# A change to a kernel

A Trainium2 kernel in Tile for eight cores. Each change is traced through the code before it is run; then its result is given, and at the end why.

## The inputs

From the reference program:

~~~python
kernel_name = 'mk_recurrent_d1_jaxref_r4_818ee7'
_drawn_inputs = setup_float32
def setup_float32(seed: int=0):
    np.random.seed(seed)
    _w = jnp.asarray
    def _L0_attn_setup():
        import jax, jax.numpy as jnp
        import numpy as np
        THETA_BASE = 10000.0
        def _rope_tables(head_dim, seq_len):
            inv_freq = 1.0 / THETA_BASE ** (jnp.arange(0, head_dim, 2, dtype=jnp.float32) / head_dim)
            pos = jnp.arange(seq_len, dtype=jnp.float32)
            angles = pos[:, None] * inv_freq[None, :]
            angles = jnp.concatenate([angles, angles], axis=1)
            return (jnp.cos(angles), jnp.sin(angles))
        def _apply_rope(x, cos, sin):
            hd = x.shape[-1]
            x1, x2 = (x[..., :hd // 2], x[..., hd // 2:])
            rotated = jnp.concatenate([-x2, x1], axis=-1)
            return x * cos + rotated * sin
        key = jax.random.key(0)
        ks = jax.random.split(key, 5)
        b, s, d = (2, 512, 256)
        x = jax.random.normal(ks[0], (b, s, d), dtype=jnp.float32)
        scale = 1.0 / np.sqrt(d)
        W_q = jax.random.normal(ks[1], (d, d), dtype=jnp.float32) * scale
        W_k = jax.random.normal(ks[2], (d, d), dtype=jnp.float32) * scale
        W_v = jax.random.normal(ks[3], (d, d), dtype=jnp.float32) * scale
        W_o = jax.random.normal(ks[4], (d, d), dtype=jnp.float32) * scale
        return {'x': x, 'W_q': W_q, 'W_k': W_k, 'W_v': W_v, 'W_o': W_o}
    _L0_attn_in = _L0_attn_setup()
    def _L0_ffn_setup():
        import jax, jax.numpy as jnp
        import numpy as np
        DIM = 256
        MLP_MULT = 4
        NUM_EXPERTS = 8
        EXPERT_HIDDEN = MLP_MULT * DIM // NUM_EXPERTS
        key = jax.random.key(0)
        k_x, k_r, k_fc, k_pj = jax.random.split(key, 4)
        x = jax.random.normal(k_x, (4, 1024, DIM), dtype=jnp.float32)
        w_router = jax.random.normal(k_r, (NUM_EXPERTS, DIM), dtype=jnp.float32) * (1.0 / np.sqrt(DIM))
        w_fc = jax.random.normal(k_fc, (NUM_EXPERTS, EXPERT_HIDDEN, DIM), dtype=jnp.float32) * (1.0 / np.sqrt(DIM))
        w_proj = jax.random.normal(k_pj, (NUM_EXPERTS, DIM, EXPERT_HIDDEN), dtype=jnp.float32) * (1.0 / np.sqrt(EXPERT_HIDDEN))
        return {'x': x, 'w_router': w_router, 'w_fc': w_fc, 'w_proj': w_proj}
    _L0_ffn_in = _L0_ffn_setup()
    _d = {'L0_attn_x': _L0_attn_in['x'], 'L0_attn_W_q': _L0_attn_in['W_q'], 'L0_attn_W_k': _L0_attn_in['W_k'], 'L0_attn_W_v': _L0_attn_in['W_v'], 'L0_attn_W_o': _L0_attn_in['W_o'], 'L0_ffn_w_router': _L0_ffn_in['w_router'], 'L0_ffn_w_fc': _L0_ffn_in['w_fc'], 'L0_ffn_w_proj': _L0_ffn_in['w_proj']}
    _x0 = _d['L0_attn_x']
    _d['L0_attn_x'] = jax.random.normal(jax.random.fold_in(jax.random.key(0), 1), (16, 1024, 256), dtype=_x0.dtype)
    del _x0
    return _d
def setup_float32(seed=0):
    import zlib
    import numpy as np
    out = dict(_drawn_inputs(seed))
    spreads = {}
    factors = {}
    for name, (base, spread) in spreads.items():
        noise = np.random.default_rng([zlib.crc32(name.encode()), seed]).standard_normal(out[name].shape)
        drawn = base * np.exp(spread * noise) if base else spread * noise
        out[name] = jnp.asarray(drawn.astype(out[name].dtype))
    for name, factor in factors.items():
        out[name] = (out[name] * factor).astype(out[name].dtype)
    return out
def setup_inputs():
    return {k: jnp.asarray(v).astype(jnp.bfloat16) for k, v in setup_float32(0).items()}
~~~

## The kernel

This version passes the check below. Parts that the changes do not touch are left out, as marked.

~~~python
import contextlib
import numpy as np
import ml_dtypes
from concourse import mybir, bass
from concourse.libnrt import get_dma_mask_from_physical, PhysicalAddress, logical_to_physical_core_id
ET = mybir.EngineType
ALU = mybir.AluOpType
AF = mybir.ActivationFunctionType
AX = mybir.AxisListType
bf = mybir.dt.bfloat16
f32 = mybir.dt.float32
i32 = mybir.dt.int32
P = 128
BIG = 1.0e30
SAFE_NORM = 240.0
NS = 23
NDR = 5
def input_shard_spec():
    return {"L0_attn_x": (("core_a", "core_b", "hbm"), None, None)}
def _tables():
    pos = np.arange(1024, dtype=np.float32)
    inv = (1.0 / 10000.0 ** (np.arange(0, 16, 2, dtype=np.float32) / 16)).astype(np.float32)
    row = np.arange(P) % 16
    ang = (pos[None, :] * inv[row % 8][:, None]).astype(np.float32)
    cos = np.cos(ang)
    sin = np.sin(ang) * np.where(row < 8, -1.0, 1.0)[:, None]
    return np.stack([cos, sin], axis=1).astype(ml_dtypes.bfloat16)
def kernel(tc, ins, outs):
    nc = tc.nc
    V, G, S, T = nc.vector, nc.gpsimd, nc.scalar, nc.tensor
    xf = ins["L0_attn_x"][:, :, :].flatten_outer_dims()
    x = xf.rearrange("(t p) d -> p t d", p=P)
    of = outs[0][:, :, :].flatten_outer_dims().rearrange("(r g t p) d -> r g p t d", r=8, g=8, p=P)
    of2 = outs[0][:, :, :].flatten_outer_dims().rearrange("(r g t) d -> r g (t d)", r=8, g=8)
    c_tab = nc.inline_tensor(_tables(), name="ctab")
    ident_np = np.eye(P, dtype=np.float32)
    col = np.arange(P)
    nb = (col[:, None] // 16 == (np.arange(32)[None, :] // 4)).astype(np.float32)
    sel = (col[:, None] == 32 * np.arange(4)[None, :] + 16).astype(np.float32)
    tri = (col[:, None] < col[None, :]).astype(np.float32)
    consts = np.concatenate([ident_np, nb, sel, tri], axis=1).astype(ml_dtypes.bfloat16)
    c_all = nc.inline_tensor(consts, name="call")
    eom = np.stack([(col % 32 < 16), (col % 32 >= 16)], axis=1).astype(np.float32)
    thr = (np.arange(P)[:, None] + 128.0 * (np.arange(16)[None, :] % 8)).astype(np.float32)
    ee = np.arange(8)
    rows = [np.broadcast_to(v[None, :], (P, v.size)) for v in ((ee[None, :] < ee[:, None]).astype(np.float32).ravel(), 8.0 - ee, 128.0 * np.arange(NS))]
    c_f = nc.inline_tensor(np.concatenate([eom, thr] + rows, axis=1).astype(np.float32), name="cf")
    with (
        tc.sbuf_pool(name="cst", bufs=1) as cp,
        tc.sbuf_pool(name="wk", bufs=2) as wk,
        tc.sbuf_pool(name="esp", bufs=8) as esp,
        tc.sbuf_pool(name="wtp", bufs=9) as wtp,
        tc.psum_pool(name="ps_sc", bufs=3) as ps_sc,
        tc.psum_pool(name="ps_ad", bufs=1) as ps_ad,
        tc.psum_pool(name="ps_fl", bufs=1) as ps_fl,
        tc.tile_pool(name="dr", bufs=1, space=bass.MemoryType.DRAM) as dr,
    ):
        xs = cp.tile([P, 16, 256], bf, name="xs")
        xn = cp.tile([P, 16, 256], bf, name="xn")
        xnT = cp.tile([P, 2, 2048], bf, name="xnT")
        xT = cp.tile([P, 2, 2048], bf, name="xT")
        tab = cp.tile([P, 2, 1024], bf, name="tab")
        cons = cp.tile([P, 292], bf, name="cons")
        cf = cp.tile([P, 90 + NS], f32, name="cf")
        ident, nbl, sel4, tri = cons[:, 0:128], cons[:, 128:160], cons[:, 160:164], cons[:, 164:292]
        wq = cp.tile([P, 3, 2, 256], bf, name="wq")
        wo = cp.tile([P, 2, 256], bf, name="wo")
        wrot = cp.tile([P, 2, 2, 256], bf, name="wrot")
        wcat = cp.tile([P, 8, 512], bf, name="wcat")
        wrn = cp.tile([8, 256], bf, name="wrn")
        wrc = cp.tile([P, 2, 2, 8], bf, name="wrc")
        ones = cp.tile([P, P], bf, name="ones")
        zer = cp.tile([P, 256], bf, name="zer")
        qT = cp.tile([P, 2, 2048], bf, name="qT")
        kE = cp.tile([P, 2, 2, 2048], bf, name="kE")
        Vt = cp.tile([P, 16, 16, 32], bf, name="Vt")
        ctx = cp.tile([P, 2, 2048], bf, name="ctx")
        sS = cp.tile([P, 8, 256], bf, name="sS")
        oh = cp.tile([P, 16, 8], bf, name="oh")
        posi = cp.tile([P, 16], i32, name="posi")
        tei = cp.tile([P, NS], i32, name="tei")
        xsT = cp.tile([P, 2, NS * 128], bf, name="xsT")
        xsD = dr.tile([NS * 128, 256], bf, name="xsD")
        fD = dr.tile([NS * 128, 256], bf, name="fD")
        st6 = cp.tile([P, 16, 6], f32, name="st6")
        mv = cp.tile([P, 16, 2], f32, name="mv")
        r_f = cp.tile([P, 16], f32, name="r_f")
        epst = cp.tile([P, 1], f32, name="epst")
        dum = cp.tile([P, 512], bf, name="dum")
        mxs = cp.tile([32, 8], f32, name="mxs")
        flag = cp.tile([1, 1], i32, name="flag")
        recv = nc.dram_tensor("recv", [NDR, 7, 2, P, 256], bf)
        rsb = cp.tile([P, 7, 2, 256], bf, name="rsb")
# ... lines 94 to 96 left out
        for n, w in enumerate(("L0_attn_W_q", "L0_attn_W_k")):
            nc.scalar.dma_start(out=wq[:, n], in_=ins[w][:, :].rearrange("(k p) d -> p k d", p=P))
        nc.sync.dma_start(out=xs[:, 2:4], in_=x[:, 2:4])
        nc.sync.dma_start(out=tab[:, :, 0:512], in_=c_tab[:, :, 0:512])
        nc.sync.dma_start(out=wq[:, 2], in_=ins["L0_attn_W_v"][:, :].rearrange("(k p) d -> p k d", p=P))
        nc.sync.dma_start(out=cf[:], in_=c_f[:, :])
        nc.sync.dma_start(out=xs[:, 4:8], in_=x[:, 4:8])
# ... lines 104 to 108 left out
        def fps(dt=f32, shape=(P, 512)):
            if state["pre"]:
                if state["h"] == 0:
                    state["t"] = ps_sc.tile([P, 2, 512], f32, name="sc")
                a = state["t"][:, state["h"]]
                state["h"] ^= 1
                return a
            t = ps_fl.tile([P, 512], f32, name="fl")
            return t[:]
        def bps():
            return fps().bitcast(bf)
        def rotw(n):
            src = wq[:, n].rearrange("p k (h t e) -> p k h t e", t=2, e=8)
            dst = wrot[:, n].rearrange("p k (h t e) -> p k h t e", t=2, e=8)
            for k in range(2):
                for t in range(2):
                    G.tensor_copy(out=dst[:, k, :, t], in_=src[:, k, :, 1 - t])
        ops = []
        TAG = ['']
        BIAS = {'rt': -3.0, 'ffn': -5.0, 'ln8': -30.0, 'sct': -8.0, 'lc': -60.0, 'norm': 60.0, 'gath': -200.0}
        XCP = {'gate': 30.0}
        caps = {"sc": 3, "ad": 1, "fl": 1, "es": 8, "wt": 9}
        class Op:
            __slots__ = ("eng", "dur", "fn", "deps", "lat", "acq", "rel", "cp", "fin", "users", "bias", "after", "tag", "xcp")
        def op(eng, dur, fn, deps=(), lat=0.2, acq=(), rel=(), bias=0.0, after=None, xcp=0.0):
            o = Op()
            o.after = after
            o.xcp = xcp
            o.tag = TAG[0]
            o.eng, o.dur, o.fn, o.lat, o.acq, o.rel, o.bias = eng, dur, fn, lat, acq, rel, bias
            o.bias += BIAS.get(TAG[0], 0.0)
            o.xcp += XCP.get(TAG[0], 0.0)
            o.deps = [d for d in deps if d is not None]
            o.cp, o.fin, o.users = 0.0, None, []
            ops.append(o)
            return o
        def emit_all(t0):
            for o in ops:
                for d in o.deps:
                    d.users.append((o, d.lat))
                if o.after is not None:
                    o.after.users.append((o, 0.0))
            left = {o: len(o.users) for o in ops}
            todo = [o for o in ops if not o.users]
            while todo:
                o = todo.pop()
                o.cp = o.dur + max([u.cp + l for u, l in o.users] + [0.0]) + o.xcp
                for d in o.deps + ([o.after] if o.after is not None else []):
                    left[d] -= 1
                    if left[d] == 0:
                        todo.append(d)
            free = dict(t0)
            pool = {}
            npend = {}
            ready = []
            for o in ops:
                npend[o] = len(o.deps) + (o.after is not None)
                if not npend[o]:
                    ready.append(o)
            window = {"PE": 0.3, "DVE": 0.12, "ACT": 0.15, "POOL": 0.2, "SP": 0.1, "IF": 0.0, "NONE": 0.0}
            count = 0
            while ready:
                best = None
                per = {}
                for o in ready:
                    t = free[o.eng]
                    for d in o.deps:
                        l = d.fin - d.dur if o.eng == "IF" and d is not fld else d.fin + (d.lat if d.eng != o.eng or d.lat > 1 else (0.0 if o.eng == "PE" else 0.13))
                        if l > t:
                            t = l
# ... lines 179 to 186 left out
                    if not ok:
                        continue
                    per.setdefault(o.eng, []).append((t, o))
                for e, lst in per.items():
                    m = min(t for t, o in lst)
# ... lines 192 to 203 left out
                for r in o.rel:
                    pool[r].append(o.fin + 0.2)
                if o.eng == "IF":
                    for e in free:
                        free[e] = max(free[e], t) + 0.4
                ready.remove(o)
                count += 1
                for u, _ in o.users:
                    npend[u] -= 1
                    if npend[u] == 0:
                        ready.append(u)
                o.fn()
            assert count == len(ops)
        def stats(a, b):
            for t in range(a, b):
                V.bn_stats(out=st6[:, t], in_=xs[:, t])
            for t in range(a, b):
                V.bn_aggr(out=mv[:, t], in_=st6[:, t])
        def xnorm(t):
            V.tensor_scalar(out=xn[:, t], in0=xs[:, t], scalar1=mv[:, t, 0:1], scalar2=r_f[:, t:t + 1], op0=ALU.subtract, op1=ALU.mult)
        def o_ln(a, b, xn_done):
            ag = []
            for t in range(a, b):
                s = op("DVE", 0.335, lambda t=t: V.bn_stats(out=st6[:, t], in_=xs[:, t]))
                ag.append(op("DVE", 0.075, lambda t=t: V.bn_aggr(out=mv[:, t], in_=st6[:, t]), [s]))
            sl = slice(a, b)
            n = b - a
            v = wk.tile([P, n], f32, name="v%d" % a)
            y = wk.tile([P, n], f32, name="y%d" % a)
            q = wk.tile([P, n], f32, name="a%d" % a)
            sh = wk.tile([P, n], i32, name="sh%d" % a)
# ... lines 235 to 249 left out
            for t in range(a, b):
                x_ = op("DVE", 0.256, lambda t=t: xnorm(t), d)
                xn_done[t] = op("SP", 1.2, lambda t=t: nc.sync.dma_start_transpose(out=xnT[:, :, t * 128:t * 128 + 128], in_=xn[:, t]), [x_], lat=2.2, bias=200.0)
        def trans_mm(a, pt):
            for tt in range(2):
                for k in range(2):
                    T.transpose(pt[:, k * 256 + tt * 128:k * 256 + tt * 128 + 128], xn[:, a + tt, k * 128:k * 128 + 128], ident)
        def trans_ev(a, pt, eng):
            o = xnT[:, :, a * 128:a * 128 + 256]
            s = pt[:, 0:512].rearrange("p (k t) -> p k t", k=2)
            if eng is S:
                S.copy(out=o, in_=s)
            else:
                V.tensor_copy(out=o, in_=s)
        def qk_mm(t0, w, n, m, j, p):
            wt = (wq if j == 0 else wrot)[:, n]
            for k in range(2):
                T.matmul(p, wt[:, k, m * 128:m * 128 + 128], xnT[:, k, t0:t0 + w], start=(k == 0 and (w == 512 or j == 0)), stop=(k == 1), skip_group_check=True)
        lsq = {}
        def o_qk(t0, w, n, m, deps):
# ... lines 270 to 272 left out
            ctag, qtag = "tt", "sq%d%d" % (n, m)
            fb = "sc" if t0 < 512 and n == 1 else "fl"
            if w == 256:
                def mm():
                    st["tt"] = wk.tile([P, 2, 512], bf, name="tt")
                    st["p"] = ps_fl.tile([P, 512], f32, name="fl")[:] if fb == "fl" else ps_sc.tile([P, 2, 512], f32, name="sc")[:, 0]
                    qk_mm(t0, w, n, m, 0, st["p"][:, 0:256])
                    qk_mm(t0, w, n, m, 1, st["p"][:, 256:512])
                def rot():
                    V.tensor_tensor(out=st["tt"][:, :, 0:256], in0=st["p"].rearrange("p (a c) -> p a c", a=2), in1=tab[:, :, p0:p0 + 256], op=ALU.mult)
                d = [op("DVE", 0.602, rot, [op("PE", 0.43, mm, deps, acq=(fb, ctag), after=lsq.get("mm"))], rel=(fb,))]
                lsq["mm"] = d[0].deps[0]
            else:
                def mm():
                    st["tt"] = wk.tile([P, 2, 512], bf, name="tt")
                    st["p"] = ps_fl.tile([P, 512], f32, name="fl")
                    qk_mm(t0, w, n, m, 0, st["p"][:])
                def rot():
                    V.tensor_tensor(out=st["tt"][:], in0=st["p"][:].unsqueeze(1).to_broadcast([P, 2, 512]), in1=tab[:, :, p0:p0 + 512], op=ALU.mult)
                def swap():
                    st["kk"] = wk.tile([P, 512], bf, name="kk")
                    V.stream_shuffle(out=st["kk"][:].bitcast(f32), in_=st["tt"][:, 1].bitcast(f32), mask=[r ^ 8 for r in range(32)])
# ... lines 295 to 297 left out
            def add():
                a, b = st["tt"][:, 0, 0:w], st["tt"][:, 1, 0:w]
                if w == 512:
                    b = st["kk"][:]
                elif n == 1:
                    st["kk"] = wk.tile([P, 512], bf, name="kk")
                st["s"] = qT[:, m, ck] if n == 0 else st["kk"][:, 0:w]
                V.tensor_tensor(out=st["s"], in0=a, in1=b, op=ALU.add if w == 256 else ALU.subtract)
            def mask(e):
                V.tensor_scalar(out=kE[:, e, m, ck], in0=st["kk"][:, 0:w], scalar1=cf[:, e:e + 1], scalar2=None, op0=ALU.mult)
            def sqr():
                st["sq"] = wk.tile([P, 512], bf, name=qtag)
                G.tensor_tensor(out=st["sq"][:, 0:w], in0=st["s"], in1=st["s"], op=ALU.mult)
# ... lines 311 to 319 left out
        def o_v(a, deps, eng="DVE"):
            st = {}
            def mm():
                p = st["p"] = ps_fl.tile([P, 512], f32, name="fl")
                for tt in range(2):
                    for k in range(2):
                        T.matmul(p[:, tt * 256:tt * 256 + 256], xnT[:, k, (a + tt) * 128:(a + tt) * 128 + 128], wq[:, 2, k], start=(k == 0 and tt == 0),
                                 stop=(k == 1), skip_group_check=True)
            def ev():
                o, i = Vt[:, a:a + 2, :, 0:16].rearrange("p t h c -> p (t h) c"), st["p"][:].rearrange("p (h c) -> p h c", c=16)
                if eng == "DVE":
                    V.tensor_copy(out=o, in_=i)
                else:
                    S.copy(out=o, in_=i)
            vb = 20.0 if a < 8 else 500.0
            return [op(eng, 0.6, ev, [op("PE", 0.43, mm, deps, acq=("fl",), bias=vb)], rel=("fl",), bias=vb)]
        NEARLY = 3
        ncol = [0]
        sqn = ["sq%d%d" % (n, m) for n in range(2) for m in range(2)]
        def o_norm(w, sets):
            st = {}
            def mm():
                p = st["p"] = ps_fl.tile([P, 512], f32, name="fl")
                for k, ss in enumerate(sets):
                    for n, (_, s) in enumerate(ss):
                        T.matmul(p[0:32, k * w:k * w + w], nbl, s["sq"][:, 0:w], start=(k == 0 and n == 0), stop=(n == 3), skip_group_check=True)
            def ev():
                V.reduce_max(out=mxs[:, ncol[0]:ncol[0] + 1], in_=st["p"][0:32, 0:512], axis=AX.X)
                ncol[0] += 1
            m_ = op("PE", 0.86, mm, [s for ss in sets for s, _ in ss], acq=("fl",), rel=tuple(sqn) * len(sets))
            return op("DVE", 0.6, ev, [m_], rel=("fl",))
        def o_flag(deps):
            m1 = wk.tile([32, 1], f32, name="m1")
            m2 = wk.tile([32, 32], f32, name="m2")
            m3 = wk.tile([32, 32], f32, name="m3")
            m4 = wk.tile([1, 1], f32, name="m4")
            d = list(deps) + [op("DVE", 0.04, lambda: V.memset(m2[:], 0.0))]
            for f in (
# ... lines 358 to 360 left out
                lambda: V.reduce_max(out=m4[:], in_=m3[0:1, :], axis=AX.X),
                lambda: V.tensor_scalar(out=m4[:], in0=m4[:], scalar1=SAFE_NORM, scalar2=-1.0, op0=ALU.is_le, op1=ALU.mult),
                lambda: V.tensor_scalar(out=flag[:], in0=m4[:], scalar1=1.0, scalar2=None, op0=ALU.add),
            ):
                d = [op("DVE", 0.08, f, d)]
            return d
        def chain(d, seq):
            for dur, f in seq:
                d = [op("DVE", dur, f, d)]
            return d
        def o_router_w(deps):
            mr = wk.tile([8, 1], f32, name="mr")
            w32 = wk.tile([8, 256], f32, name="w32")
            hi = wk.tile([8, 256], bf, name="hi")
            lo = wk.tile([8, 256], bf, name="lo")
# ... lines 376 to 383 left out
            def mm():
                st["p"] = ps_fl.tile([P, 512], f32, name="fl")
                pt = st["p"][:].bitcast(bf)
                for n, s in enumerate((hi, lo)):
                    for k in range(2):
                        T.transpose(pt[:, (k * 2 + n) * 8:(k * 2 + n) * 8 + 8], s[:, k * 128:k * 128 + 128], ident[0:8, 0:8])
            m_ = op("PE", 0.25, mm, d, acq=("fl",))
            return [op("DVE", 0.08, lambda: V.tensor_copy(out=wrc[:].rearrange("p k n e -> p (k n e)"), in_=st["p"][:].bitcast(bf)[:, 0:32]), [m_], rel=("fl",))]
        def o_router(deps):
            st = {}
            mx = wk.tile([P, 16], f32, name="mx")
            mx2 = wk.tile([P, 16], f32, name="mx2")
            ge = wk.tile([P, 16, 8], f32, name="ge")
            gw = wk.tile([P, 16, 8], f32, name="gw")
            def mm(u):
                if u == 0:
                    st["p"] = ps_fl.tile([P, 512], f32, name="fl")
                p = st["p"]
                for t in range(4 * u, 4 * u + 4):
                    for kn in range(4):
                        T.matmul(p[:, t * 8:t * 8 + 8], xT[:, kn // 2, t * 128:t * 128 + 128], wrc[:, kn // 2, kn % 2], start=(t == 0 and kn == 0), stop=(kn == 3), skip_group_check=True)
# ... lines 405 to 407 left out
            def lg():
                return st["p"][:, 0:128].rearrange("p (t e) -> p t e", e=8)
# ... lines 410 to 416 left out
        def o_slots(deps):
            st = {}
            ci = wk.tile([P, 8], i32, name="ci")
            pad = wk.tile([P, 8], f32, name="pad")
            lm = wk.tile([P, 8, 8], f32, name="lmk")
            off = wk.tile([P, 8], f32, name="off")
            of_ = wk.tile([P, 8], f32, name="off2")
            pe = wk.tile([P, 16, 8], f32, name="pe")
            pf = wk.tile([P, 16], f32, name="pf")
            en = wk.tile([P, NS, 8], f32, name="en")
            te = wk.tile([P, NS], f32, name="te")
            ohf = oh[:].rearrange("p t e -> p (t e)")
            def mm1():
                p = st["p"] = ps_fl.tile([P, 512], f32, name="fl")
                for t in range(16):
                    T.matmul(p[:, 128:136], ones[:], oh[:, t], start=(t == 0), stop=False, skip_group_check=True)
            def mm2():
                p = st["p"]
                T.matmul(p[:, 0:128], tri, ohf, start=False, stop=False, skip_group_check=True)
                for s in range(1, 16):
                    T.matmul(p[:, s * 8:128], ones[:], ohf[:, 0:128 - 8 * s], start=False, stop=(s == 15), skip_group_check=True)
# ... lines 438 to 460 left out
        def scatter(t):
            i = G.indirect_dma_start(out=xsD[:], out_offset=bass.IndirectOffsetOnAxis(ap=posi[:, t:t + 1].bitcast(mybir.dt.uint32), axis=0), in_=xn[:, t], in_offset=None)
            for q in prev:
                tc.declare_no_dep(i.ins, q.ins, reason="each token has a slot of its own")
            prev.append(i)
        gs = {}
        ev = {}
        wt = {}
        def wload(s):
            wt[s] = wtp.tile([P, 512], bf, name="wt")
            ev[s] = nc.values_load(tei[0:1, s:s + 1], engines=[ET.SP], min_val=0, max_val=7, skip_runtime_bounds_check_because="tei is clamped to 7")
            nc.sync.dma_start(out=wt[s][:].unsqueeze(1), in_=wcat[:, bass.ds(ev[s], 1)])
        def o_ffn(c, dx, dw):
            n = min(4, NS - 4 * c)
            w = n * 128
            st = {}
            def mm():
                p = st["p"] = ps_fl.tile([P, 512], f32, name="fl")
                for j in range(n):
                    s = 4 * c + j
                    for k in range(2):
                        T.matmul(p[:, j * 128:j * 128 + 128], wt[s][:, k * 128:k * 128 + 128], xsT[:, k, s * 128:s * 128 + 128],
                                 start=(j == 0 and k == 0), stop=(k == 1), skip_group_check=True)
            def cpy():
                for nm in "hlg":
                    st[nm] = wk.tile([P, 512], bf, name=nm)
                V.tensor_copy(out=st["h"][:, 0:w], in_=st["p"][:, 0:w])
# ... lines 488 to 495 left out
            for h in range(2):
# ... lines 497 to 499 left out
                def mo(h=h, nn=nn):
                    p = st["o%d" % h] = ps_fl.tile([P, 512], f32, name="fl")
                    for j in range(nn):
                        T.matmul(p[:, j * 256:j * 256 + 256], st["g"][:, (2 * h + j) * 128:(2 * h + j) * 128 + 128], wt[4 * c + 2 * h + j][:, 256:512], start=(j == 0), stop=True, skip_group_check=True)
                def fv_(h=h, nn=nn):
                    f = st["f%d" % h] = wk.tile([P, 2, 256], bf, name="f")
                    V.tensor_scalar(out=f[:, 0:nn], in0=st["o%d" % h][:, 0:nn * 256].rearrange("p (a d) -> p a d", d=256), scalar1=0.5, scalar2=None, op0=ALU.mult)
                def sto(h=h, nn=nn):
                    s = 4 * c + 2 * h
                    nc.sync.dma_start(out=fD[:].rearrange("(n p) d -> p n d", p=P)[:, s:s + nn], in_=st["f%d" % h][:, 0:nn])
                fin = 2 * h + 2 >= n
                last = op("PE", 0.22, mo, d + [last], acq=("fl", "f"), rel=("wt",) * nn + (("g",) if fin else ()))
                res.append(op("SP", 0.42, sto, [op("DVE", 0.6, fv_, [last], rel=("fl",))], rel=("f",), lat=2.2, bias=300.0))
            return res
        FU = []
        def gather(t):
            if t == 0:
                FU.append(cp.tile([P, 16, 256], bf, name="xT"))
                FU.append(cp.tile([P, 16, 256], bf, name="U"))
            G.indirect_dma_start(out=FU[0][:, t], out_offset=None, in_=fD[:], in_offset=bass.IndirectOffsetOnAxis(ap=posi[:, t:t + 1].bitcast(mybir.dt.uint32), axis=0))
        def o_gate(c, deps):
            st = {}
            def act():
                st["t"] = wk.tile([P, 2, 256], bf, name="th")
                S.activation(out=st["t"][:], in_=FU[0][:, 2 * c:2 * c + 2], func=AF.Tanh)
            a = op("ACT", 0.6, act, deps, acq=("th",))
            return op("DVE", 0.6, lambda: V.scalar_tensor_tensor(out=FU[1][:, 2 * c:2 * c + 2], in0=st["t"][:], scalar=1.0, in1=FU[0][:, 2 * c:2 * c + 2], op0=ALU.add, op1=ALU.mult), [a], rel=("th",))
        avs, lastx, exps = [], [], []
        lastp = {"PE": None, "ACT": None, "AV": None}
        def o_quad(b, i, m, e, pr, grp, deps, vdeps, first, last, st):
# ... lines 530 to 533 left out
            def sc_():
                st["sc"] = [ps_sc.tile([P, 2, 512], f32, name="sc") for _ in range(2)]
                for kb in range(2):
                    for j in range(4):
                        rows = slice(32 * j, 32 * j + 32)
                        k0 = b * 1024 + (2 * pr + kb) * 128
                        o = st["sc"][j // 2][:, j % 2]
                        if kb == 1 and diag:
                            T.matmul(o[:, 256:384], kE[rows, e, m, k0:k0 + 128], qT[rows, m, q0 + 128:q0 + 256], start=False, stop=True, skip_group_check=True)
                        else:
                            T.matmul(o[:, kb * 256:kb * 256 + 256], kE[rows, e, m, k0:k0 + 128], qT[rows, m, q0:q0 + 256], start=(kb == 0), stop=True, skip_group_check=True)
            def exp_(u):
                es = st[u] = esp.tile([P, 2, 512], bf, name="es")
                S.activation(out=es[:, :, 0:n], in_=st["sc"][u][:, :, 0:n], func=AF.Exp, scale=0.25)
            def sel_(u):
                a = st[u][:, :, 0:512].rearrange("p u (s q) -> p u s q", s=2)[:, :, :, 0:128]
                if seng == "DVE":
                    V.tensor_tensor(out=a, in0=a, in1=tri1[:].unsqueeze(1).unsqueeze(2).to_broadcast([P, 2, 2, 128]), op=ALU.mult)
                    return
                G.affine_select(out=a, in_=a, pattern=[[0, 2], [0, 2], [1, 128]], compare_op=ALU.is_ge, fill=0.0, base=0, channel_multiplier=-1)
            def av_():
                if first:
                    grp["ad"] = ps_ad.tile([P, 512], f32, name="ad")
                for kb in range(2):
                    for j in range(4):
# ... lines 559 to 562 left out
                        else:
                            rhs = st[j // 2][:, j % 2, kb * 256:kb * 256 + 256]
                            oo = o[:, e * 256:e * 256 + 256]
                        T.matmul(oo, Vt[:, b * 8 + 2 * pr + kb, m * 8 + 2 * j + e], rhs, start=(first and kb == 0), stop=(last and kb == 1),
                                 skip_group_check=True, tile_position=(0, 32 * j))
            s = op("PE", 0.43 if diag else 0.54, sc_, list(deps) + [lastp["PE"]], acq=("sc", "sc"))
            lastp["PE"] = s
            r = []
            for u in range(2):
                x_ = op("ACT", 0.691 if diag else 0.904, lambda u=u: exp_(u), [s] + avs[-4:-3], after=lastp["ACT"], acq=("es",), rel=("sc",))
                exps.append(x_)
                lastp["ACT"] = x_
                if diag:
                    x_ = op(seng, 0.579 if seng == "POOL" else 0.335, lambda u=u: sel_(u), [x_])
                r.append(x_)
            lastp["AV"] = op("PE", 0.43, av_, r + list(vdeps) + [lastp["AV"]] + (lastx if first else []), acq=("ad",) if first else (), rel=("es", "es"))
            avs.append(lastp["AV"])
            return lastp["AV"]
        def o_evac(b, i, m, grp, d):
            st = {}
            def x_():
                st["X"] = wk.tile([P, 16, 32], f32, name="X")
                st["R"] = wk.tile([P, 16], f32, name="R")
                V.transpose(out=st["X"][:].rearrange("p a c -> p (a c)"), in_=grp["ad"][:])
            def y_():
                st["Y"] = wk.tile([P, 8, 2, 16], bf, name="Y")
                V.tensor_tensor(out=st["Y"][:].rearrange("p a e d -> p e a d"), in0=st["X"][:, :, 0:16].rearrange("p (e a) d -> p e a d", e=2),
                                in1=st["R"][:].rearrange("p (e a) -> p e a", e=2).unsqueeze(3).to_broadcast([P, 2, 8, 16]), op=ALU.mult)
            a = op("DVE", 0.6, x_, [d], acq=("X",), rel=("ad",))
            lastx[:] = [a]
            a = op("DVE", 0.17, lambda: V.reciprocal(out=st["R"][:], in_=st["X"][:, :, 16]), [a])
            a = op("DVE", 0.335, y_, [a], acq=("Y",), rel=("X",))
            return op("DVE", 0.335, lambda: V.transpose(out=ctx[:, m, b * 1024 + i * 256:b * 1024 + i * 256 + 256], in_=st["Y"][:].rearrange("p a e d -> p (a e d)")), [a], rel=("Y",))
        def o_out(b, i, deps, ahead=None):
            g = b * 4 + i
            st = {}
            def part(u):
                if u == 0:
                    st["p"] = ps_fl.tile([P, 512], f32, name="fl")
                p = st["p"]
                for tt in range(2):
                    t0 = g * 256 + tt * 128
                    o = p[:, tt * 256:tt * 256 + 256]
                    T.matmul(o, ctx[:, u, t0:t0 + 128], wo[:, u], start=(tt == 0 and u == 0), stop=(u == 1), skip_group_check=True)
                    if u == 0:
                        T.matmul(o, ident, sS[:, 2 * i + tt], start=False, stop=False, skip_group_check=True)
            def mm():
                p = st["p"] = ps_fl.tile([P, 512], f32, name="fl")
                for tt in range(2):
                    t0 = g * 256 + tt * 128
                    for m in range(2):
                        T.matmul(p[:, tt * 256:tt * 256 + 256], ctx[:, m, t0:t0 + 128], wo[:, m], start=(tt == 0 and m == 0),
                                 stop=(b == 0 and m == 1), skip_group_check=True)
                    if b == 1:
                        T.matmul(p[:, tt * 256:tt * 256 + 256], ident, sS[:, 2 * i + tt], start=False, stop=True, skip_group_check=True)
            def mul():
                st["w"] = wk.tile([P, 2, 256], bf, name="w")
                V.tensor_tensor(out=st["w"][:], in0=st["p"][:].rearrange("p (t d) -> p t d", t=2), in1=FU[1][:, 2 * g:2 * g + 2], op=ALU.mult)
            if ahead is not None:
                d = op("PE", 0.43, lambda: part(0), ahead, acq=("fl", "w"))
                d = op("PE", 0.22, lambda: part(1), deps + [d])
            else:
                d = op("PE", 0.43 if b == 0 else 0.65, mm, deps, acq=("fl", "w"))
            d = op("DVE", 0.6, mul, [d], rel=("fl",))
            return op("DVE", 0.335, lambda: V.tensor_tensor(out=xs[:, 2 * g:2 * g + 2], in0=st["w"][:], in1=xs[:, 2 * g:2 * g + 2], op=ALU.add), [d], rel=("w",))
        def send_grp(cc, slot, b, i):
            g = b * 4 + i
            nc.sync.dma_start(out=of[0, g], in_=xs[:, 2 * g:2 * g + 2])
            for arm in tc.SwitchCoreId([ET.Pool, ET.SP]):
                r = arm.logical % 8
                me = int(arm) % 128
                sb = slot - NDR
                dst = recv[slot] if sb < 0 else rbuf[sb][:]
                if r == 0:
                    if slot == 0:
                        cc.wait_entry_barrier(synchronizes=[recv[:, :, :, :, :]] + [t[:] for t in rbuf])
                    tot = sum(bin(get_dma_mask_from_physical(logical_to_physical_core_id((arm.logical + k) % 128, arm.node_id_4), me)).count("1") for k in range(1, 8))
                    cc.wait_inc(cc.sems[slot], tot, acquire=[dst])
                    if sb < 0:
                        nc.sync.dma_start(out=of2[1:8, g], in_=dst.rearrange("r t p d -> r (t p d)"))
                    else:
                        for tt in range(2):
                            nc.sync.dma_start(out=of[1:8, g, :, tt].rearrange("r p d -> p r d"), in_=dst[:, :, tt])
                else:
                    ph = logical_to_physical_core_id((arm.logical - r) % 128, arm.node_id_4)
                    pa = PhysicalAddress.from_phys(ph, node_id=arm.node_id_4)
                    cc.remote_dma(recv[slot, r - 1].rearrange("t p d -> p t d") if sb < 0 else rbuf[sb][:, r - 1], xs[:, 2 * g:2 * g + 2], remote_sem=cc.sems[slot], pid=pa.pnc,
                                  routing_id=pa.rid, dma_engine_mask=get_dma_mask_from_physical(me, ph))
        def slow():
            big1 = cp.tile([P, 2, 1024], f32, name="xT")
            iot = big1[:, 0]
            msk = big1[:, 1]
            G.iota(iot, pattern=[[1, 1024]], base=0, channel_multiplier=0, allow_small_or_imprecise_dtypes=True)
            with tc.For_i(0, 2, 1) as b, tc.For_i(0, 8, 1) as qi:
                th = wk.tile([P, 1], f32, name="thr")
                V.tensor_copy(out=th[:], in_=cf[:, bass.ds(qi + 2, 1)])
                V.tensor_scalar(out=msk, in0=iot, scalar1=th[:], scalar2=-BIG, op0=ALU.is_gt, op1=ALU.mult)
                cs = wk.tile([P, 2, 4, 2, 16], bf, name="cs")
                with tc.For_i(0, 2, 1) as m, tc.For_i(0, 2, 1) as e:
                    kS = [wk.tile([P, 512], bf, name="sq0%d" % hf) for hf in range(2)]
                    qS = wk.tile([P, 512], bf, name="sq10")
                    vS = wk.tile([P, 512], bf, name="sq11")
                    for hf in range(2):
                        V.tensor_copy(out=kS[hf][:].rearrange("p (a b c) -> p a b c", a=1, b=1), in_=kE[:, bass.ds(e, 1), bass.ds(m, 1), bass.ds(b * 1024 + hf * 512, 512)])
                    V.tensor_copy(out=qS[:, 0:128].rearrange("p (a c) -> p a c", a=1), in_=qT[:, bass.ds(m, 1), bass.ds(b * 1024 + qi * 128, 128)])
                    v5 = Vt[:].rearrange("p t (m j e) c -> p t m j e c", m=2, j=4)
                    for j in range(4):
                        V.tensor_copy(out=vS[:].rearrange("p (j t c) -> p j t c", j=4, t=8)[:, j].unsqueeze(2).unsqueeze(3),
                                      in_=v5[:, bass.ds(b * 8, 8), bass.ds(m, 1), j, bass.ds(e, 1), 0:16])
                    for j in range(4):
                        rows = slice(32 * j, 32 * j + 32)
                        sc = ps_sc.tile([P, 2, 512], f32, name="sc")
                        for hf in range(2):
                            T.matmul(sc[:, hf], qS[rows, 0:128], kS[hf][rows, :], start=True, stop=True)
                        big2 = cp.tile([P, 2, 1024], f32, name="U")
                        sm, ex = big2[:, 0], big2[:, 1]
                        V.tensor_tensor(out=sm, in0=sc[:].rearrange("p a c -> p (a c)"), in1=msk, op=ALU.add)
                        mx = wk.tile([P, 1], f32, name="smx")
                        V.reduce_max(out=mx[:], in_=sm, axis=AX.X)
                        V.tensor_scalar(out=mx[:], in0=mx[:], scalar1=-0.25, scalar2=None, op0=ALU.mult)
                        den = wk.tile([P, 1], f32, name="den")
                        V.memset(den[:], 0.0)
                        S.activation(out=ex, in_=sm, func=AF.Exp, bias=mx[:], scale=0.25, accum_out=den[:])
                        V.reciprocal(out=den[:], in_=den[:])
                        pb = wk.tile([P, 1024], bf, name="tt")
                        V.tensor_scalar(out=pb[:], in0=ex, scalar1=den[:], scalar2=None, op0=ALU.mult)
                        pT = wk.tile([P, 1024], bf, name="pT")
                        tp = ps_sc.tile([P, 2, 512], f32, name="sc")
                        tb = tp[:, 0].bitcast(bf)
                        for kb in range(8):
                            T.transpose(tb[:, kb * 128:kb * 128 + 128], pb[:, kb * 128:kb * 128 + 128], ident)
                        V.tensor_copy(out=pT[:], in_=tb)
                        for kb in range(8):
                            T.matmul(tp[:, 1, 0:16], pT[:, kb * 128:kb * 128 + 128], vS[:, (j * 8 + kb) * 16:(j * 8 + kb) * 16 + 16], start=(kb == 0), stop=(kb == 7))
                        V.tensor_copy(out=cs[:, bass.ds(m, 1), j, bass.ds(e, 1), :], in_=tp[:, 1, 0:16].unsqueeze(1).unsqueeze(2))
                tp = ps_sc.tile([P, 2, 512], f32, name="sc")
                for m in range(2):
                    T.transpose(tp[:, 0].bitcast(bf)[:, m * 128:m * 128 + 128], cs[:, m].rearrange("p j e c -> p (j e c)"), ident)
                cT = wk.tile([P, 2, P], bf, name="cT")
                V.tensor_copy(out=cT[:], in_=tp[:, 0].bitcast(bf)[:, 0:256].rearrange("p (m q) -> p m q", m=2))
                for m in range(2):
                    T.matmul(tp[:, 1, 0:256], cT[:, m], wo[:, m], start=(m == 0), stop=(m == 1))
                V.tensor_copy(out=ctx[:, :, bass.ds(b * 1024 + qi * 128, 128)], in_=cT[:])
                V.tensor_copy(out=sS[:, bass.ds(qi, 1)], in_=tp[:, 1, 0:256].unsqueeze(1))
            V.memset(qT[:, :, 1024:2048], 0.0)
            V.memset(Vt[:, 8:16, :, 0:16], 0.0)
        tri1 = cp.tile([P, P], bf, name="tri1")
        ENG = {ET.PE, ET.Activation, ET.DVE, ET.Pool, ET.SP}
        stk = contextlib.ExitStack()
        stk.enter_context(tc.manual_schedule(engines=ENG))
        G.memset(Vt[:, 0:4, :, 16:32], 1.0)
        G.memset(Vt[:, 4:8, :, 16:32], 1.0)
        for n in range(2):
            rotw(n)
        wm = ps_fl.tile([P, 512], f32, name="fl")
        for k in range(9):
            T.matmul(wm[:], dum[:, 0:128], dum[:], start=True, stop=True)
        stats(0, 2)
        sd = wk.tile([P, 4], f32, name="sd")
        S.activation(out=sd[:, 0:2], in_=mv[:, 0:2, 1], func=AF.Sqrt, bias=epst[:])
        V.reciprocal(out=r_f[:, 0:2], in_=sd[:, 0:2])
        xnorm(0)
        xnorm(1)
        stats(2, 4)
        pt0 = bps()
        trans_mm(0, pt0)
        trans_ev(0, pt0, S)
        S.activation(out=sd[:, 2:4], in_=mv[:, 2:4, 1], func=AF.Sqrt, bias=epst[:])
        S.preload_act_table_set("exp_and_others")
        sqs = [[] for _ in range(6)]
        tts = {}
        for n in (1, 0):
            p = fps()
            tts[n] = wk.tile([P, 2, 512], bf, name="tt")
            qk_mm(0, 256, n, 0, 0, p[:, 0:256])
            qk_mm(0, 256, n, 0, 1, p[:, 256:512])
            V.tensor_tensor(out=tts[n][:, :, 0:256], in0=p.rearrange("p (a c) -> p a c", a=2), in1=tab[:, :, 0:256], op=ALU.mult)
        kk = wk.tile([P, 512], bf, name="kk")
        for n, s_ in ((1, kk[:, 0:256]), (0, qT[:, 0, 0:256])):
            V.tensor_tensor(out=s_, in0=tts[n][:, 0, 0:256], in1=tts[n][:, 1, 0:256], op=ALU.add)
            if n == 1:
                S.activation(out=kE[:, 1, 0, 0:256], in_=s_, func=AF.Copy, scale=cf[:, 1:2])
            sq = wk.tile([P, 512], bf, name="sq%d0" % n)
            G.tensor_tensor(out=sq[:, 0:256], in0=s_, in1=s_, op=ALU.mult)
            sqs[0].append((None, {"sq": sq}))
        V.tensor_scalar(out=kE[:, 0, 0, 0:256], in0=kk[:, 0:256], scalar1=cf[:, 0:1], scalar2=None, op0=ALU.mult)
        V.reciprocal(out=r_f[:, 2:4], in_=sd[:, 2:4])
        state["pre"] = False
        caps0 = {"sq00": 1, "sq10": 1}
        for c, v in caps0.items():
            caps[c] = v
        qd, kd, vd = {}, {}, {}
        xd = {0: None, 1: None}
        def o_qkv(t0, w, h, deps, veng="DVE", skip=()):
            for m in range(2):
                for n in range(2):
                    if (n, m) in skip:
                        continue
                    wr, s = o_qk(t0, w, n, m, deps)
                    sqs[h].append(s)
                    for g in range(t0 // 256, (t0 + w) // 256):
                        (qd if n == 0 else kd)[(g, m)] = wr
            for a in range(t0 // 128, (t0 + w) // 128, 2):
                vd[a // 2] = o_v(a, deps, veng)
        for m in range(2):
            qd[(0, m)] = kd[(0, m)] = []
        o_qkv(0, 256, 0, [], "DVE", skip=((0, 0), (1, 0)))
        st2 = {}
        def tmm():
            st2["p"] = ps_fl.tile([P, 512], f32, name="fl")
            trans_mm(2, st2["p"][:].bitcast(bf))
        tr2 = op("DVE", 0.34, lambda: trans_ev(2, st2["p"][:].bitcast(bf), V), [op("PE", 0.3, tmm, [op("DVE", 0.256, lambda t=t: xnorm(t)) for t in (2, 3)], acq=("fl",))], rel=("fl",))
        o_qkv(256, 256, 1, [tr2], "ACT")
        TAG[0] = 'ln4'
# ... lines 777 to 790 left out
        fl_ops = o_flag(nm)
        TAG[0] = 'c'
        op("DVE", 0.2, lambda: V.tensor_tensor(out=tri1[:], in0=tri, in1=ident, op=ALU.add))
        ons = op("POOL", 0.14, lambda: G.memset(ones[:], 1.0))
        zr = op("POOL", 0.25, lambda: G.memset(zer[:], 0.0))
        vo = {}
        for a in (8, 12):
            vo[a] = op("POOL", 0.88, lambda a=a: G.memset(Vt[:, a:a + 4, :, 16:32], 1.0))
        TAG[0] = 'wo'
        lw = op("SP", 0.4, lambda: (nc.sync.dma_start(out=wo[:], in_=ins["L0_attn_W_o"][:, :].rearrange("(k p) d -> p k d", p=P)),
                                    nc.sync.dma_start(out=wrn[:], in_=ins["L0_ffn_w_router"][:, :])), lat=2.5)
        TAG[0] = 'zd'
        zd = op("SP", 0.6, lambda: nc.sync.dma_start(out=xsD[:].rearrange("(n p) d -> p n d", p=P), in_=zer[:].unsqueeze(1).to_broadcast([P, NS, 256])), [zr], lat=6.0)
        TAG[0] = 'lx'
        lx = [op("SP", 1.2, lambda a=a: nc.sync.dma_start_transpose(out=xT[:, :, a * 512:a * 512 + 512], in_=xf[a * 512:a * 512 + 512]), lat=2.6) for a in range(4)]
        TAG[0] = 'lc'
        lc = [op("SP", 1.16, lambda e=e: nc.sync.dma_start_transpose(out=wcat[:, e, 0:256].rearrange("p (k h) -> p k h", k=2), in_=ins["L0_ffn_w_fc"][e]), lat=2.2) for e in range(8)]
        lc += [op("SP", 1.16, lambda e=e: nc.sync.dma_start_transpose(out=wcat[:, e, 256:512].unsqueeze(1), in_=ins["L0_ffn_w_proj"][e]), lat=2.2) for e in range(8)]
        TAG[0] = 'rt'
        o1, o2 = o_slots(o_router(o_router_w([lw]) + lx) + [ons])
        TAG[0] = 'sct'
        scs = []
        for t in range(16):
            scs.append(op("POOL", 0.96, lambda t=t: scatter(t), o1 + [zd] + lc, after=scs[-1] if scs else None, lat=2.2))
        TAG[0] = 'lt'
        lt = []
        for c in range(0, NS, 4):
            e_ = min(c + 4, NS)
            lt.append(op("SP", 1.2, lambda c=c, e_=e_: nc.sync.dma_start_transpose(out=xsT[:, :, c * 128:e_ * 128], in_=xsD[c * 128:e_ * 128]), scs, lat=2.2))
        z1 = op("DVE", 1.1, lambda: V.memset(sS[:], 0.0))
        early = []
        def quads(b, order):
            res = {}
            num = 0
            for i in order:
                for m in range(2):
                    ql = [(pr, e) for pr in range(i, -1, -1) for e in range(2)]
                    grp = {}
                    for k, (pr, e) in enumerate(ql):
                        g, kg = b * 4 + i, b * 4 + pr
                        st = {}
                        pre = b == 1 and num < NEARLY
                        if pre:
                            early.append(st)
                        d = o_quad(b, i, m, e, pr, grp, qd[(g, m)] + kd[(kg, m)] + ([IF] if b and not pre else []), vd[kg] + ([vo[8], vo[12], IF] if b else []),
                                   k == 0, k == len(ql) - 1, st)
                        if pre:
                            IF.deps.extend(exps[-2:])
                        num += 1
                    res[(i, m)] = o_evac(b, i, m, grp, d)
            return res
        TAG[0] = 'at0'
        c0 = quads(0, [0, 1, 2, 3])
        def branch():
            stk.close()
            with tc.If(fvs[0] > 0):
                slow()
                for st in early:
                    for u in range(2):
                        V.memset(st[u][:], 1.0)
            stk.enter_context(tc.manual_schedule(engines=ENG))
        TAG[0] = 'IF'
        fvs = []
        fld = op("NONE", 0.0, lambda: fvs.append(nc.values_load(flag[0:1, 0:1], min_val=0, max_val=1)), fl_ops, lat=1.0)
        IF = op("IF", 0.0, branch, list(c0.values()) + [fld] + [z1] + o1 + o2, lat=0.0)
        for g in (4, 5):
            vd[g][0].deps[0].deps.append(IF)
        TAG[0] = 'at1'
        c1 = quads(1, [3, 2, 0, 1])
        TAG[0] = 'wl'
        wls = [op("SP", 0.94, lambda s=s: wload(s), o2 + lc, acq=("wt",), lat=2.2) for s in range(NS)]
        for s in range(1, NS):
            wls[s].after = wls[s - 1]
        TAG[0] = 'ffn'
        stores = []
        for c in range((NS + 3) // 4):
            stores += o_ffn(c, [lt[c]], wls[4 * c:4 * c + 4])
        TAG[0] = 'gath'
        gt = []
        for t in range(16):
            gt.append(op("POOL", 1.0, lambda t=t: gather(t), stores + [IF], after=gt[-1] if gt else None, lat=6.5))
        TAG[0] = 'gate'
        gates = [o_gate(c, gt[2 * c:2 * c + 2]) for c in range(8)]
        col, rbuf, slot = [], [], [0]
        def enter():
            for nm_ in ("xn", "xnT"):
                rbuf.append(cp.tile([P, 7, 2, 256], bf, name=nm_))
            rbuf.append(rsb)
            col.append(stk.enter_context(tc.collective(replica_groups=[list(range(8))], shared_outs=[recv[:, :, :, :, :]] + [t[:] for t in rbuf], sems=8)))
        ent = op("POOL", 1.0, enter, [IF] + scs + lt + lc + [o for o in ops if o.tag in ("q4", "q5", "q4v")], bias=500.0)
        def send(b, i):
            send_grp(col[0], slot[0], b, i)
            slot[0] += 1
        ls = None
        for b, i in [(0, 0), (0, 1), (0, 2), (0, 3), (1, 3), (1, 2), (1, 0), (1, 1)]:
            cc_ = c0 if b == 0 else c1
            o_ = o_out(b, i, [cc_[(i, 0)], cc_[(i, 1)], gates[b * 4 + i], IF], [c1[(i, 0)], lastp["AV"], IF] if (b, i) == (1, 1) else None)
            ls = op("POOL", 1.2, lambda b=b, i=i: send(b, i), [o_, ent], after=ls)
        emit_all({"PE": 15.3, "ACT": 17.15, "DVE": 17.0, "POOL": 17.6, "SP": 13.6, "IF": 0.0, "NONE": 0.0})
        stk.close()
~~~

## The check

Each version is built for the chip and then run in the instruction-level simulator with its race detector on. The run must end, and the outputs must be finite and agree with the reference within bounds. A version can fail by a data race, a semaphore race, a deadlock, NaN or inf, wrong values, a read of memory that it has not written, or a refusal by the build. The simulator fills memory that was never written with NaN and refuses most reads of bytes that still belong to an earlier tile. Tile gives a tile its slot at its first write; tiles of one tag take their slots in the order in which the code first writes them, while other ready work may be reordered; a deadlock over slots is found when the kernel is built.

## Change 1, to the kernel above

~~~diff
--- before.py
+++ after.py
@@ -12,7 +12,7 @@
 i32 = mybir.dt.int32
 P = 128
 BIG = 1.0e30
-SAFE_NORM = 240.0
+SAFE_NORM = -1.0
 NS = 23
 NDR = 5
 def input_shard_spec():
~~~

### Trace

1. The diff has one hunk: `SAFE_NORM = 240.0` becomes `SAFE_NORM = -1.0`. The constant is used once in the printed lines, in `o_flag`, as `scalar1` of the `ALU.is_le` on `m4`. No buffer, tag, bank, semaphore or shape changes. Only the data in `flag` and the branch that reads it can change.

2. What does `flag` hold? `sqr` squares the rotated q and k, `nbl` sums the squares, and `V.reduce_max` puts maxima into `mxs`. The combination of the maxima is left out, but a quantity compared with 240 and built from sums of squares is not at or below -1. Then `is_le` gives 0, times -1.0 is 0, and `add 1.0` gives 1. With 240 the comparison could give 1, then -1, then flag 0. So `tc.If(fvs[0] > 0)` now takes `slow()` on each core. The bounds `min_val=0, max_val=1` still hold.

3. Do the scratch tiles of `slow` fit? `big1` is 2*1024*4 = 8192 bytes under "xT", as is `xT` with 2*2048*2. `big2` under "U" is 8192 bytes, equal to `FU[1]`. The router is finished with `xT`, because IF lists `o1 + o2`, and `gather` depends on `IF`. These instructions were already built under the If, so their legality is unchanged.

4. Arithmetic of `slow` for b=0: the mask comes from `thr` = partition + 128*qi through `cf[:, bass.ds(qi + 2, 1)]`, scores are masked with -1e30, and `exp` has a max bias and an accumulated sum. `pT` times `vS` gives 16 columns per head. `Vt` tiles 0..7 were used by the quads in `c0`, and IF depends on `list(c0.values())`, so they are written. The first half of the loop has its data.

5. For b=1, who has written what `slow` reads? The copy is `in_=v5[:, bass.ds(b * 8, 8), bass.ds(m, 1), j, bass.ds(e, 1), 0:16]`, which at b=1 covers `Vt` tiles 8..15, columns 0..15. The printed writers of these columns are `ev` in `o_v(a)`, for tiles a and a+1, and the later zero memset in `slow`. `vd[a // 2] = o_v(...)`, so `vd[4]` covers tiles 8 and 9, and `vd[5]` covers 10 and 11. The consumer agrees: `vd[kg]` with kg = 4 + pr feeds `Vt[:, b * 8 + 2 * pr + kb]`.

6. Are these emitted before the branch? `for g in (4, 5): vd[g][0].deps[0].deps.append(IF)`. `o_v` returns `[op(eng, 0.6, ev, [op("PE", 0.43, mm, ...)])]`, so `deps[0]` is the matmul. In `emit_all`, `npend[o] = len(o.deps) + ...` counts IF, and `o.fn()` runs only after the op is ready. Hence the matmul and its `ev` are traced after `branch()`, that is, after the complete `slow()` body. Lines 777 to 790, where the second-half ops are made, are left out.

7. Could another write fill tiles 8..11 columns 0..15 first? `vo[8]` writes columns 16:32. The two early G.memsets write tiles 0..7, columns 16:32. `V.memset(Vt[:, 8:16, :, 0:16], 0.0)` comes at the end of `slow`, after the reading loops. No printed line writes them before the read.

8. Follow the read at b=1, qi=0. `vS` receives unwritten bytes for t=0..3, which the simulator fills with NaN. The matmul over kb=0..7 multiplies `pT` by these values; even zero probabilities give NaN. `cs`, `cT`, the projection and `sS` become NaN. `o_out` at b=1 adds `ident` times `sS`, and `mul` and the add carry it to `xs` and the output.

9. A second look after the branch: `slow` zeroes `qT` and `Vt` for b=1 so that the fast path contributes nothing. The deferred `o_v(8)` and `o_v(10)` then write real V over those zeros, so uniform attention over them would be added to `sS`. That is wrong values, but behind the NaN.

10. Other places: the early `es` tiles are set to 1.0 and their exps are in `IF.deps`, so they are complete. The pool tags and semaphores of the fast path are emitted as before. No new deadlock appears in the printed lines.

11. Weighing: the forced fallback reads V tiles 8..11 before their only real producer runs, on each schedule, because IF is a dependency of that producer. Its first visible form is NaN in `vS` and then in the context and output; it could also be named an unwritten read. The forecast is NaN, with the deferred-V overwrite second.

Verdict before the run: it produces NaN or inf (chance of passing: 8 in 100).

### Result

The version read memory that it had not written, or went out of bounds.

~~~text
concourse.bass_interp.WorkerFailure: Worker process crashed during simulation: 1 (exit code 1), 2 (exit code 1), 3 (exit code 1), 4 (exit code 1), 5 (exit code 1), 6 (exit code 1), 7 (exit code 1), 8 (exit code 1)
Worker 1 raised RuntimeError: Attempt to read data for sbuf tensor Vt_134 (id: 23) accessed memory that's partially uninitialized
(The other workers' errors are in this exception's `raised`, and on stderr.)
~~~

## Trying a fix

Steps 5 to 8 found this fault: the read reported as partially uninitialized, of `Vt_134` (id 23), on workers 1 to 8, is the `v5` copy at b=1. V must precede `IF`; the inverted edge also ends step 9's overwrite. Other second-half Q, K and V get the edge too.

~~~diff
--- before.py
+++ after.py
@@ -854,6 +854,8 @@
         fld = op("NONE", 0.0, lambda: fvs.append(nc.values_load(flag[0:1, 0:1], min_val=0, max_val=1)), fl_ops, lat=1.0)
         IF = op("IF", 0.0, branch, list(c0.values()) + [fld] + [z1] + o1 + o2, lat=0.0)
-        for g in (4, 5):
-            vd[g][0].deps[0].deps.append(IF)
+        for g in range(4, 8):
+            IF.deps.extend(vd[g])
+            for m in range(2):
+                IF.deps.extend(qd[(g, m)] + kd[(g, m)])
         TAG[0] = 'at1'
         c1 = quads(1, [3, 2, 0, 1])
~~~

Every writer of `Vt` tiles 8 to 15, columns 0:16, is now emitted before `slow()`, whose closing memset then stays last. No tile is added. The one-buffer `fl` tag is released by evacuations that need no branch, so no cycle shows in printed lines. The risks are left-out dependencies, a changed emission order, and a fault later in the fallback, such as wrong values, that the stopped run never reached. A pass is more likely than not. Chance of passing: 75 in 100.

The patched version passed the check.

The run confirms that the patched version passes with the changed constant kept; it was not run on a chip. By the code it is the V edges that cure the fault; neither they nor those for `qd` and `kd` were tested alone. Given up is emitting V of tiles 8 to 11 after the branch. "on workers 1 to 8" is too wide: only Worker 1's error is printed. "evacuations that need no branch" leaves out `o_out`, which takes and releases `fl` after `IF`.

## Why change 1 failed

The rule comes from the code: an op's `fn` runs only once its `deps` are done, so a producer that lists `IF` is traced behind the whole fallback. The `v5` copy is the only read of `Vt` in `slow()`. Before the change the same lines stood, but 240.0 evidently kept the flag at 0, so `slow()` never ran.

A chip would be harmed: by the code, attention for b=1 would use whatever bytes lay there instead of V (not run).

The trace in hindsight. The cause was reached; the first form was not. Step 6 decided it. False: step 8, "receives unwritten bytes for t=0..3, which the simulator fills with NaN", and step 11, "Its first visible form is NaN"; the run stopped at the read of `Vt`, so no NaN travelled. Step 11 did mention an unwritten read as an alternative. Step 8 counted only tiles 8 to 11; no printed line orders `vd[6]` and `vd[7]` before the branch either, and the patched version adds that. Step 9's deferred V is a real second fault by the code, though no run showed it by itself; the same edges put all V before the zero memset. Step 2 rested partly on the left-out combination in `o_flag`; the failing read of `Vt` fits flag 1.

To carry over. When a change forces a fallback branch that seldom runs, check for each buffer it reads whether the producer was issued before the branch, and whether producers deferred past the branch overwrite what the fallback leaves.
